# A change to a kernel

A Trainium2 kernel in raw Bass. Each change is traced through the code before it is run; then its result is given, and at the end why.

## The inputs

From the reference program:

~~~python
kernel_name = 'mk_xattn_ffn_d2_seqx_r2_54a787'
~~~

The reference program's inputs, by name, type and shape:

~~~text
x: float32 [2, 2048, 512]
ctx_1024: float32 [2, 128, 512]
itok_BxS_0_511: int32 [2, 2048]
L0_xattn_Wq: float32 [512, 512]
L0_xattn_Wkv: float32 [1024, 512]
L0_xattn_Wo: float32 [512, 512]
L0_ffn_rhs: float32 [512, 512]
L1_xattn_in_proj_weight: float32 [1536, 512]
L1_xattn_in_proj_bias: float32 [1536]
L1_xattn_out_w: float32 [512, 512]
L1_xattn_out_b: float32 [512]
L1_ffn_w_switch: float32 [512, 8]
L1_ffn_b_switch: float32 [8]
L1_ffn_w1: float32 [8, 512, 2048]
L1_ffn_b1: float32 [8, 2048]
L1_ffn_w2: float32 [8, 2048, 512]
L1_ffn_b2: float32 [8, 512]
~~~

## The kernel

This version passes the check below. Parts that the changes do not touch are left out, as marked.

~~~python
import numpy as np
import concourse.bass as bass
from concourse import mybir
from contextlib import ExitStack
P = 128
B, S, D = 2, 2048, 512
T = B * S
KEYS = 128
H, HD = 16, 32
KC = D // P
HPC = H // KC
SUP = 512
NSUB = SUP // P
NSUP = T // SUP
NSUP_B = NSUP // B
NT = T // P
E, F = 8, 2048
CAP = T // 2 // E
RT = CAP // P
NU, UF = 4, F // 4
UC = UF // P
LOOKBACK = 3
ROW = D + 4
EPS = 1e-5
SCALE = HD ** -0.5
HIDE = -1e30
MAGIC = 1.5 * 2.0 ** 23
NOWHERE = 1 << 20
UNITS = KC * NSUB
ROWS_BUF = 4
LAG = 3
XT_AT = (3, 4, 5, 6)
Q_AT = (7, 9, 13, UNITS)
PV_AT = tuple(NSUB * (m + 1) + LAG for m in range(KC - 1)) + (UNITS,)
TAIL_STEP = (2, 1)
def tail_at(layer, j):
    return 9 + TAIL_STEP[layer] * j
def build(nc, x, ctxT, segT, seg, wq0, wkv0, wo0, rhs, wqkv1, bq1, bk1, bv1, wo1, bo1,
          wsw, bsw, w1, b1, w2, b2, out):
    fp32, bf16, f32r = mybir.dt.float32, mybir.dt.bfloat16, mybir.dt.float32r
    i32, u32 = mybir.dt.int32, mybir.dt.uint32
    ALU, ACT, AX = mybir.AluOpType, mybir.ActivationFunctionType, mybir.AxisListType
    x2_dram = nc.dram_tensor("x2_scratch", [T, D], fp32, kind="Internal").ap()
    slots_dram = nc.dram_tensor("slots_scratch", [E * CAP, ROW], fp32, kind="Internal").ap()
    x_tiles = x.rearrange("(n p) d -> n p d", p=P)
    x2_tiles = x2_dram.rearrange("(n p) d -> n p d", p=P)
# ... lines 47 to 49 left out
    with ctx:
        attn = ExitStack()
        ctx.enter_context(attn)
        def keep(name, shape, dt):
            return ctx.enter_context(nc.sbuf_tensor(name, shape, dt))
        def sb(name, shape, dt):
            return attn.enter_context(nc.sbuf_tensor(name, shape, dt))
        def sem(name):
            return ctx.enter_context(nc.semaphore(name))
        ident = keep("ident", [P, P], fp32)
        eps_half = keep("eps_half", [P, 8], fp32)
        moments = keep("moments", [P, NSUB, 6], fp32)
# ... lines 62 to 71 left out
        w_stage = sb("w_stage", [P, KC, D], fp32)
        xa = sb("xa", [P, NSUB, D], fp32)
        xb = sb("xb", [P, NSUB, D], fp32)
        xT_hi, xT_lo = sb("xT_hi", [P, KC, SUP], f32r), sb("xT_lo", [P, KC, SUP], f32r)
        qT_hi, qT_lo = sb("qT_hi", [P, KC, SUP], f32r), sb("qT_lo", [P, KC, SUP], f32r)
        prow = sb("prow", [P, ROWS_BUF, HPC * KEYS], fp32)
# ... lines 78 to 132 left out
        kT0 = xs[:, 1:3, 0:D].rearrange("p a (c n) -> p a c n", c=2)
        ctxT_sb = xa[:, 0:2, :].rearrange("p a (c n) -> p (a c) n", c=2)
        kT = (kT0, kT1)
        attn.close()
        moe = ExitStack()
        ctx.enter_context(moe)
        def mb(name, shape, dt):
            return moe.enter_context(nc.sbuf_tensor(name, shape, dt))
        NR = NU
# ... lines 142 to 150 left out
        y_sb = mb("y_sb", [P, RT, D], fp32)
        e_moments = mb("e_moments", [P, RT, 6], fp32)
        e_mean_var = mb("e_mean_var", [P, RT, 2], fp32)
        e_var_eps = mb("e_var_eps", [P, RT], fp32)
        e_rstd = mb("e_rstd", [P, RT], fp32)
        tok_id = mb("tok_id", [P, RT], u32)
        banks = [ctx.enter_context(nc.psum_tensor(f"bank{i}", [P, 512], fp32)) for i in range(8)]
        row_bank, pT_bank = banks[0:2], banks[2:4]
        ctx_bank, tail_bank = banks[4], banks[5]
        counts = tail_bank[:, 2 * NSUB * E:(3 * NSUB + 1) * E]
        g_bank = banks[6:8]
        hb_bank, y_bank, tt_bank = banks[0:2], banks[2:4], banks[4:6]
        ld_w = {n: sem("ld_" + n) for n in
                ("ctx", "wk0", "wv0", "wk1", "wv1", "wq0", "wo0", "wq1", "wo1", "rhs", "small", "bv", "bo")}
        consts_ready, pool_step, dve_step = sem("consts_ready"), sem("pool_step"), sem("dve_step")
        bias_scaled, tail_free = sem("bias_scaled"), sem("tail_free")
        k_done, k_evac, v_done, v_evac = sem("k_done"), sem("k_evac"), sem("v_done"), sem("v_evac")
        kd_hi_done, kd_done = sem("kd_hi_done"), sem("kd_done")
        wq_hi_done, wq_done, wo_hi_done, wo_done = (sem("wq_hi_done"), sem("wq_done"),
# ... lines 170 to 177 left out
        stats, aggr, rstd_step, rstd_done, xn_done = (sem("stats"), sem("aggr"), sem("rstd_step"),
                                                      sem("rstd_done"), sem("xn_done"))
        xT_done, xT_hi_done, xT_lo_done = sem("xT_done"), sem("xT_hi_done"), sem("xT_lo_done")
        q_done, q_hi_done, q_lo_done = sem("q_done"), sem("q_hi_done"), sem("q_lo_done")
        rows_done, max_done, exp_done = sem("rows_done"), sem("max_done"), sem("exp_done")
        total_done, inv_done, norm_done = sem("total_done"), sem("inv_done"), sem("norm_done")
        pT_done, pT_evac, pv_done = sem("pT_done"), sem("pT_evac"), sem("pv_done")
# ... lines 185 to 206 left out
        SMALL = [(seg_col[:, :], segT), (bq_sb[:, :], bq1), (bk_sb[:, :], bk1),
                 (wsw_sb[:, :, :], wsw.rearrange("(k p) n -> p k n", p=P)), (bsw_sb[:, :], bsw), (b1_sb[:, :], b1)]
        ROUTE_STEPS = 22
        def bodies(engine, L, emit, loads=False):
            if L == 0:
                emit(L, -1, True, False, False, 0)
                emit(L, 0, True, True, False, 0)
            else:
                emit(L, 0, True, True, True, 0)
            with engine.Fori(1, NSUP_B - 1) as i:
                emit(L, i, True, True, True, 0)
            emit(L, NSUP_B - 1, True, True, True, 0)
            with engine.Fori(NSUP_B, NSUP - 1 - loads) as i:
                emit(L, i, True, True, True, 1)
            if loads:
                emit(L, NSUP - 2, True, True, True, 1)
            emit(L, NSUP - 1, L == 0, True, True, 1)
            if L == 1:
                emit(L, NSUP, False, False, True, 1)
        def at(i, value):
            return isinstance(i, int) and i == value
        def layers(L, i):
            return (1 if at(i, NSUP - 1) else L), (0 if at(i, 0) else L)
        X2_FIRST = 16 * E * RT // NSUB
        PLAIN_FIRST = 16
        PLAIN_ALL = PLAIN_FIRST + 16 * NT
        def mm3(out, a_hi, a_lo, b_hi, b_lo, start, stop):
            nc.tensor.matmul(out, a_hi, b_hi, start=start, stop=False)
            nc.tensor.matmul(out, a_hi, b_lo, start=False, stop=False)
            return nc.tensor.matmul(out, a_lo, b_hi, start=False, stop=stop)
        def wait(e, s, v):
            if not isinstance(v, int) or v > 0:
                e.wait_ge(s, v)
        def wait_apart(e, s, v):
            wait(e, s, v)
            e.sem_inc(met, 1)
        def cols128(n):
            return slice(n * P, (n + 1) * P)
        block = ctx.enter_context(nc.Block())
        @block.sync
        def _(sp):
            def load(dst, src, s):
                sp.dma_start(dst, src).then_inc(s, 16)
            def chunked(w):
                return w.rearrange("(k p) n -> p k n", p=P)
# ... lines 252 to 271 left out
            def load_xa(L, i, j):
                wait(sp, xT_done, NSUB * (NSUP * L + i - 1) + j + 1)
                if L == 1:
                    sp.wait_ge(x2_store[j], X2_FIRST + 16 * (i + 1))
                load(xa[:, j, :], (x_tiles, x2_tiles)[L][NSUB * i + j, :, :], xa_load[j])
            def load_xb(L, i, j):
                wait(sp, res_done, NSUB * (NSUP * L + i - 1) + j + 1)
                load(xb[:, j, :], (x_tiles, x2_tiles)[L][NSUB * i + j, :, :], xb_load[j])
            def body(L, i, front, middle, tail, batch):
                FL, TL = layers(L, i)
# ... lines 282 to 326 left out
            def rows_load(e):
                wait(sp, e_T, RT * e)
                for r in range(RT):
                    load(tokn[:, r, :], slot_tiles[RT * e + r, :, 0:D], tokn_load)
            def result_loads(e):
                wait(sp, e_yout, RT * e)
                for r in range(RT):
                    load(tok[:, r, :], slot_tiles[RT * e + r, :, :], tok_load)
                load(b2_sb[:, :], b2[bass.ds(e, 1), :].to_broadcast([P, D]), b2_load)
            def unit_loads(e, u):
                wait(sp, e_h, UC * (NU * (e - 1) + u + 1))
                load(w1_raw[:, u, :, :], w1_u[e, u, :, :, :], w_load[0][u])
                wait(sp, w_lo_done, NU * (e - 1) + u + 1)
                load(w2_raw[:, u, :, :], w2_u[e, u, :, :, :], w_load[1][u])
            def expert(e, more):
                for u in range(NU):
                    unit_loads(e, u)
                if more:
                    rows_load(e + 1)
                result_loads(e)
# ... lines 347 to 352 left out
        def _(pool):
            g = nc.gpsimd
            steps = [0]
            def step(ins):
                steps[0] += 1
                ins.then_inc(pool_step, 1)
                pool.wait_ge(pool_step, steps[0])
# ... lines 360 to 381 left out
            def inverse_root(ve, mv, r, ready, count, mid, mid_count, done):
                wait_apart(pool, ready, count)
                g.tensor_scalar(ve[:, :], mv[:, :, 1], EPS, 0.0, ALU.add, ALU.add).then_inc(mid, 1)
                pool.wait_ge(mid, mid_count)
                n = ve.shape[1]
                g.tensor_tensor(r[:, :], ve[:, :], eps_half[:, 0:n], ALU.pow).then_inc(done, 1)
            def body(L, i, front, middle, tail, batch):
                n, nf, nb = NSUP * L + i, NSUP * L + i + 1, NSUP * L + i - 1
                FL, TL = layers(L, i)
                def bias_xb(j):
                    pool.wait_ge(xb_load[j], 16 * (nb + 1))
                    g.tensor_tensor(xb[:, j, :], xb[:, j, :], bo_sb[:, :], ALU.add).then_inc(xb_biased, 1)
                def normalise(u):
                    pool.wait_ge(inv_done, UNITS * n + u + 1)
                    pu = prow[:, u % ROWS_BUF, :].rearrange("p (g k) -> p g k", g=HPC)
                    g.tensor_tensor(pu, pu, inv[:, u % ROWS_BUF, :].unsqueeze(2).to_broadcast([P, HPC, KEYS]),
                                    ALU.mult).then_inc(norm_done, 1)
# ... lines 399 to 424 left out
            def roots(e):
                inverse_root(e_var_eps, e_mean_var, e_rstd, e_aggr, RT * (e + 1), e_rstd_step, e + 1, e_rstd_done)
            def scatter(e):
                for r in range(RT):
                    wait_apart(pool, e_yout, RT * e + r + 1)
                    pool.indirect_dma_start(
                        out, bass.IndirectOffsetOnAxis(ap=tok_id[:, r:r + 1], axis=0),
                        y_sb[:, r, :], None, bounds_check=T - 1, oob_is_err=False).then_inc(y_store, 16)
# ... lines 433 to 440 left out
        def _(act):
            a = nc.scalar
            def k_copy(L):
                for m in range(KC):
                    act.wait_ge(k_done, KC * L + m + 1)
                    bank = g_bank[m % 2][:, 0:B * KEYS]
                    if L == 0:
                        a.activation(kT[L][:, m // 2, m % 2, :], bank, ACT.Copy).then_inc(k_evac, 1)
                    else:
                        a.activation(kT[L][:, m // 2, m % 2, :], bank, ACT.Identity, bias=bk_sb[:, m:m + 1]).then_inc(k_evac, 1)
            def k_high(L, b):
                act.wait_ge(k_evac, KC * (L + 1))
                if L == 0:
                    act.wait_ge(consts_ready, 2)
                else:
                    act.wait_ge(rows_done, UNITS * NSUP_B * (b + 1))
                for g in range(HPC):
                    rows = slice(HD * g, HD * (g + 1))
                    a.activation(kd_hi[rows, b, :, cols128(g)].rearrange("p (a c) n -> p a c n", c=2),
                                 kT[L][rows, :, :, b * KEYS:(b + 1) * KEYS],
                                 ACT.Copy).then_inc(kd_hi_done, 1)
# ... lines 462 to 471 left out
            def body(L, i, front, middle, tail, batch):
                n, nf, nb = NSUP * L + i, NSUP * L + i + 1, NSUP * L + i - 1
                FL, TL = layers(L, i)
                def exps(u):
                    act.wait_ge(max_done, UNITS * n + u + 1)
                    wait(act, pT_done, UNITS * n + u + 1 - ROWS_BUF)
                    for g in range(HPC):
                        e = a.activation(prow[:, u % ROWS_BUF, cols128(g)], row_bank[u % 2][:, cols128(g)], ACT.Exp,
                                         bias=neg_max[:, u % ROWS_BUF, g:g + 1],
                                         accum_out=sums[:, u % ROWS_BUF, g:g + 1])
                    e.then_inc(exp_done, 1)
                def probs_copy(u):
                    m, j = divmod(u, NSUB)
                    act.wait_ge(pT_done, UNITS * n + u + 1)
                    if j == 0:
                        wait(act, pv_done, KC * n + m - 1)
                    a.activation(probs[:, HPC * (m % 2):HPC * (m % 2 + 1), cols128(j)],
                                 pT_bank[u % 2][:, :].rearrange("p (g t) -> p g t", g=HPC),
                                 ACT.Copy).then_inc(pT_evac, 1)
                def x_high(j):
                    act.wait_ge(xT_done, NSUB * nf + j + 1)
                    wait(act, q_done, KC * nf)
                    a.activation(xT_hi[:, :, cols128(j)], tail_bank[:, :].rearrange("p (k t) -> p k t", k=KC),
                                 ACT.Copy).then_inc(xT_hi_done, 1)
                def q_high(m):
                    act.wait_ge(q_done, KC * nf + m + 1)
                    if FL == 0:
                        a.activation(qT_hi[:, m, :], g_bank[m % 2][:, :], ACT.Copy).then_inc(q_hi_done, 1)
                    else:
                        a.activation(qT_hi[:, m, :], g_bank[m % 2][:, :], ACT.Identity,
                                     bias=bq_sb[:, m:m + 1]).then_inc(q_hi_done, 1)
                def c_high(m):
                    act.wait_ge(pv_done, KC * n + m + 1)
                    wait(act, o_done, NSUB * n)
                    a.activation(cT_hi[:, m, :], ctx_bank[:, :], ACT.Copy).then_inc(c_hi_done, 1)
                def integers(j):
                    act.wait_ge(f_round, NSUB * nb + j + 1)
                    a.activation(zb[:, :], xn[:, j, :], ACT.Identity, bias=minus_magic[:, 0:1]).then_inc(f_z, 1)
                def integers_copy(j):
                    act.wait_ge(f_zT, NSUB * nb + j + 1)
                    a.activation(zT[:, :, :], tail_bank[:, 0:D // 2].bitcast(bf16).rearrange("p (k t) -> p k t", k=KC),
                                 ACT.Copy).then_inc(f_zT_evac, 1)
                def route_copy(j):
                    act.wait_ge(r_T, NSUB * (i - 1) + j + 1)
                    a.activation(xrT[:, :, :], tail_bank[:, :].rearrange("p (k t) -> p k t", k=KC),
                                 ACT.Copy).then_inc(r_T_evac, 1)
                def logits_bias(j):
                    act.wait_ge(r_log, NSUB * (i - 1) + j + 1)
                    a.activation(logT[:, cols128(j)], tail_bank[0:E, 0:P], ACT.Identity,
                                 bias=bsw_sb[:, 0:1]).then_inc(r_log_evac, 1)
                for u in range(UNITS + 1):
                    if middle and u >= LAG:
                        probs_copy(u - LAG)
                    if middle and u < UNITS:
                        exps(u)
                    for j in range(NSUB):
                        if tail and TL == 1 and u == tail_at(1, j) + 1:
                            logits_bias(j)
                        if tail and u == tail_at(TL, j):
                            (integers_copy, route_copy)[TL](j)
                        if tail and TL == 0 and u == tail_at(0, j) - 1:
                            integers(j)
                        if front and u == XT_AT[j]:
                            x_high(j)
                    for m in range(KC):
# ... lines 537 to 562 left out
            def split_high(e, u):
                c = NU * e + u
                act.wait_ge(w_load[1][u], 16 * (e + 1))
                wait(act, e_y, c - 1)
                a.activation(w2_hi[:, u % 2, :, :], w2_raw[:, u, :, :], ACT.Copy).then_inc(w_hi_done, 1)
            def hidden(e, u):
                c = NU * e + u
                for f in range(UC):
                    act.wait_ge(e_h, UC * c + f + 1)
                    if f == 0:
                        wait(act, e_hlo, c - 1)
                    a.activation(hid[:, u % 2, f, :], hb_bank[f % 2][:, 0:CAP], ACT.Relu,
                                 bias=b1_sb[:, bass.ds(c * UC + f, 1)]).then_inc(e_relu, 1)
                act.wait_ge(e_relu, UC * (c + 1))
                wait(act, e_y, c - 1)
                a.activation(h_hi[:, u % 2, :, :], hid[:, u % 2, :, :], ACT.Copy).then_inc(e_hhi, 1)
            def rows_copy(e):
                for r in range(RT):
                    act.wait_ge(e_T, RT * e + r + 1)
                    a.activation(tT[:, :, cols128(r)], tt_bank[r][:, :].rearrange("p (k t) -> p k t", k=KC),
                                 ACT.Copy).then_inc(e_T_evac, 1)
# ... lines 584 to 587 left out
            def expert(e, more):
                for u in range(NU):
                    hidden(e, u)
                    if u < NU - 1:
                        split_high(e, u + 1)
                    elif more:
                        rows_copy(e + 1)
                        split_high(e + 1, 0)
# ... lines 596 to 600 left out
        def _(dve):
            v = nc.vector
            steps = [0]
            def step(ins):
                steps[0] += 1
                ins.then_inc(dve_step, 1)
                dve.wait_ge(dve_step, steps[0])
            def v_copy(L):
                for b in range(B):
                    dve.wait_ge(v_done, B * L + b + 1)
                    if L == 0:
                        v.tensor_copy(v_sb[:, L, b, :], row_bank[b][:, :]).then_inc(v_evac, 1)
                    else:
                        v.tensor_tensor(v_sb[:, L, b, :], row_bank[b][:, :], bv_sb, ALU.add).then_inc(v_evac, 1)
            def k_low(L, b):
                for g in range(HPC):
                    rows = slice(HD * g, HD * (g + 1))
                    dve.wait_ge(kd_hi_done, HPC * (B * L + b) + g + 1)
                    v.tensor_tensor(kd_lo[rows, b, :, cols128(g)].rearrange("p (a c) n -> p a c n", c=2),
                                    kT[L][rows, :, :, b * KEYS:(b + 1) * KEYS],
                                    kd_hi[rows, b, :, cols128(g)].bitcast(fp32).rearrange("p (a c) n -> p a c n", c=2),
                                    ALU.subtract).then_inc(kd_done, 1)
            v.memset(kd_lo[:, :, :, :].bitcast(fp32), 0.0).then_inc(dve_step, 1)
            steps[0] += 1
            dve.wait_ge(consts_ready, 3)
            v.tensor_copy(identb[:, :], ident[:, :]).then_inc(dve_consts, 1)
            dve.wait_ge(dve_step, steps[0])
            k_low(0, 0)
# ... lines 629 to 656 left out
            def moments_means(n_rows, mom, mv, s1, s2, n):
                for j in range(n_rows):
                    wait_apart(dve, s1, n_rows * n + j + 1)
                    v.bn_aggr(mv[:, j, :], mom[:, j, :]).then_inc(s2, 1)
            def body(L, i, front, middle, tail, batch):
                n, nf, nb = NSUP * L + i, NSUP * L + i + 1, NSUP * L + i - 1
                FL, TL = layers(L, i)
                def row_max(u):
                    dve.wait_ge(rows_done, UNITS * n + u + 1)
                    v.tensor_reduce(neg_max[:, u % ROWS_BUF, :],
                                    row_bank[u % 2][:, :].rearrange("p (g k) -> p g k", g=HPC), AX.X, ALU.max,
                                    negate=True).then_inc(max_done, 1)
                def row_sums(u):
                    b = u % ROWS_BUF
                    dve.wait_ge(exp_done, UNITS * n + u + 1)
                    if L == 0:
                        at_last = prow[:, b, :].rearrange("p (g k) -> p g k", g=HPC)[:, :, KEYS - 1]
                        tile = bass.ds(i * NSUB + u % NSUB, 1)
                        v.scalar_tensor_tensor(totals[:, b, :], at_last, more[:, tile], sums[:, b, :],
                                               ALU.mult, ALU.add).then_inc(total_done, 1)
                        v.tensor_scalar(at_last, at_last, times[:, tile], 0.0, ALU.mult, ALU.add)
                        dve.wait_ge(total_done, UNITS * i + u + 1)
                        v.reciprocal(inv[:, b, :], totals[:, b, :]).then_inc(inv_done, 1)
                    else:
                        v.reciprocal(inv[:, b, :], sums[:, b, :]).then_inc(inv_done, 1)
                def normalise(j):
                    if j == 0:
                        dve.wait_ge(rstd_done, nf + 1)
                    v.tensor_scalar(xa[:, j, :], xa[:, j, :], mean_var[:, j, 0:1], rstd[:, j:j + 1],
                                    ALU.subtract, ALU.mult).then_inc(xn_done, 1)
                def x_low(j):
                    dve.wait_ge(xT_hi_done, NSUB * nf + j + 1)
                    v.tensor_tensor(xT_lo[:, :, cols128(j)], tail_bank[:, :].rearrange("p (k t) -> p k t", k=KC),
                                    xT_hi[:, :, cols128(j)].bitcast(fp32), ALU.subtract).then_inc(xT_lo_done, 1)
                def c_low(m):
                    dve.wait_ge(c_hi_done, KC * n + m + 1)
                    v.tensor_tensor(cT_lo[:, m, :], ctx_bank[:, :], cT_hi[:, m, :].bitcast(fp32),
                                    ALU.subtract).then_inc(c_lo_done, 1)
                def tail_norm(j):
                    if j == 0:
                        dve.wait_ge(t_rstd_done, nb + 1)
                        if TL == 1:
                            dve.wait_ge(plain_store, PLAIN_FIRST + 16 * NSUB * (i - 1))
                    v.tensor_scalar(xn[:, j, :], xs[:, j, 0:D], t_mean_var[:, j, 0:1], t_rstd[:, j:j + 1],
                                    ALU.subtract, ALU.mult).then_inc(txn_done, 1)
                def quantise(j):
                    c = 4 * (NSUB * nb + j)
                    dve.wait_ge(txn_done, NSUB * nb + j + 1)
                    v.tensor_reduce(amax[:, j:j + 1], xn[:, j, :], AX.X, ALU.max,
                                    apply_absolute_value=True).then_inc(f_step, 1)
                    dve.wait_ge(f_step, c + 1)
                    v.tensor_scalar(lscale[:, j:j + 1], amax[:, j:j + 1], 1e-12,
                                    float(np.float32(1) / np.float32(127)), ALU.max, ALU.mult).then_inc(f_step, 1)
                    dve.wait_ge(f_step, c + 2)
                    v.reciprocal(linv[:, j:j + 1], lscale[:, j:j + 1]).then_inc(f_step, 1)
                    dve.wait_ge(f_step, c + 3)
                    v.tensor_scalar(xn[:, j, :], xn[:, j, :], linv[:, j:j + 1], -127.0,
                                    ALU.mult, ALU.max).then_inc(f_step, 1)
                    dve.wait_ge(f_step, c + 4)
                    v.tensor_scalar(xn[:, j, :], xn[:, j, :], 127.0, MAGIC, ALU.min, ALU.add).then_inc(f_round, 1)
                def dequantise(j):
                    dve.wait_ge(f_acc, NSUB * nb + j + 1)
                    v.scalar_tensor_tensor(xn[:, j, :], tail_bank[:, :], lscale[:, j:j + 1], rscale[:, :],
                                           ALU.mult, ALU.mult).then_inc(f_deq, 1)
                count = [0]
                def link(ins):
                    count[0] += 1
                    ins.then_inc(r_step, 1)
                    dve.wait_ge(r_step, ROUTE_STEPS * (i - 1) + count[0])
                def mark(ins):
                    count[0] += 1
                    ins.then_inc(r_step, 1)
                def choose():
                    dve.wait_ge(r_lt, i)
                    v.tensor_copy(logits[:, :, :], tail_bank[:, 0:NSUB * E].rearrange("p (j e) -> p j e", e=E))\
                        .then_inc(r_lt_evac, 1)
                    wait_apart(dve, r_lt_evac, i)
# ... lines 734 to 765 left out
                def plain(j):
                    v.scalar_tensor_tensor(xn[:, j, :], xn[:, j, :], scale_t[:, j:j + 1], xs[:, j, 0:D],
                                           ALU.mult, ALU.add).then_inc(r_plain, 1)
                def window_ends():
                    dve.wait_ge(seg_load, 16 * (i + 2))
                    v.tensor_scalar(seg_f[:, :], seg_row[:, :], 0.0, float(KEYS - 1 + LOOKBACK),
                                    ALU.max, ALU.min).then_inc(hide_step, 1)
                    dve.wait_ge(hide_step, 2 * (i + 1) + 1)
                    v.tensor_scalar(seg_f[:, :], seg_f[:, :], key_num[:, 0:1], LOOKBACK / 2,
                                    ALU.subtract, ALU.subtract).then_inc(hide_step, 1)
                def distances():
                    dve.wait_ge(hide_step, 2 * (i + 2))
                    v.tensor_tensor(seg_f[:, :], seg_f[:, :], seg_f[:, :], ALU.mult).then_inc(hide_wide, 1)
                def hide():
                    dve.wait_ge(hide_wide, i + 2)
                    wait(dve, rows_done, UNITS * (i + 1))
                    v.tensor_scalar(hideT[:, :], seg_f[:, :], (LOOKBACK / 2 + 0.1) ** 2, HIDE,
                                    ALU.is_gt, ALU.mult).then_inc(hide_done, 1)
                def q_low(m):
                    dve.wait_ge(q_hi_done, KC * nf + m + 1)
                    if FL == 0:
                        v.tensor_tensor(qT_lo[:, m, :], g_bank[m % 2][:, :], qT_hi[:, m, :].bitcast(fp32),
                                        ALU.subtract).then_inc(q_lo_done, 1)
                    else:
                        v.scalar_tensor_tensor(qT_lo[:, m, :], g_bank[m % 2][:, :], bq_sb[:, m:m + 1],
                                               qT_hi[:, m, :].bitcast(fp32), ALU.add, ALU.subtract)\
                            .then_inc(q_lo_done, 1)
                def residual(j):
                    dve.wait_ge(o_done, NSUB * nb + j + 1)
                    if TL == 0:
                        dve.wait_ge(xb_load[j], 16 * (nb + 1))
                        dve.wait_ge(x2_store[j], X2_FIRST + 16 * nb)
                    else:
                        dve.wait_ge(xb_biased, NSUB * (i - 1) + j + 1)
                        dve.wait_ge(xs_free, i)
                    v.tensor_tensor(xs[:, j, 0:D], g_bank[j % 2][:, :], xb[:, j, :], ALU.add).then_inc(res_done, 1)
                for u in range(UNITS + 1):
                    if middle and u < UNITS:
                        row_max(u)
                    if front and FL == 0 and u == UNITS - 1:
                        hide()
                    if middle and u:
                        row_sums(u - 1)
                    if tail and 1 <= u <= NSUB:
                        residual(u - 1)
                    if front and u == 0:
                        for j in range(NSUB):
                            dve.wait_ge(xa_load[j], 16 * (nf + 1))
                            v.bn_stats(moments[:, j, :], xa[:, j, :]).then_inc(stats, 1)
                    if front and u == 0:
                        moments_means(NSUB, moments, mean_var, stats, aggr, nf)
                    if tail and 2 <= u < 2 + NSUB:
                        j = u - 2
                        dve.wait_ge(res_done, NSUB * nb + j + 1)
                        v.bn_stats(t_moments[:, j, :], xs[:, j, 0:D]).then_inc(t_stats, 1)
                    if tail and u == 1 + NSUB:
                        moments_means(NSUB, t_moments, t_mean_var, t_stats, t_aggr, nb)
                    if front and FL == 0 and u == 1:
                        window_ends()
                    if front and u == 2:
                        normalise(0)
                    if front and u == 2:
                        normalise(1)
                    if front and u == 3:
                        normalise(2)
                    if front and u == 4:
                        normalise(3)
                    if front and FL == 0 and u == 6:
                        distances()
                    for j in range(NSUB):
                        if front and u == XT_AT[j] + 1:
                            x_low(j)
                    for m in range(KC):
                        if middle and m < KC - 1 and u == PV_AT[m] + 1:
                            c_low(m)
                        if front and m < KC - 1 and u == Q_AT[m] + 1:
                            q_low(m)
                    for j in range(NSUB):
                        if tail and TL == 0 and u == tail_at(0, j) + 1:
                            dequantise(j)
                        if tail and u == tail_at(TL, j) - 2:
                            tail_norm(j)
                            if TL == 0:
                                quantise(j)
                    if tail and TL == 1 and u == 14:
                        choose()
                    if tail and TL == 1 and u == 16:
                        place_tokens()
                    if L == 0 and at(i, NSUP - 1) and u == 0:
                        dve.wait_ge(wq_hi_done, 2)
# ... lines 856 to 858 left out
                        k_low(1, 0)
                    if L == 1 and at(i, 0) and u == 4:
                        k_low(1, 1)
                    if L == 1 and at(i, 0) and u == 7:
                        dve.wait_ge(wo_hi_done, 2)
                        v.tensor_tensor(wo_lo[:, :, :], w_stage[:, :, :], wo_hi[:, :, :].bitcast(fp32),
                                        ALU.subtract).then_inc(wo_done, 1)
                if front:
                    q_low(KC - 1)
                if middle:
                    c_low(KC - 1)
                if tail and TL == 1:
                    for j in range(NSUB):
                        plain(j)
                if L == 1 and at(i, 0):
                    dve.wait_ge(f_deq, NT)
                    dve.sem_inc(tail_free, 1)
                    dve.sem_inc(plain_store, PLAIN_FIRST)
            bodies(dve, 0, body)
            bodies(dve, 1, body)
            def split_low(e, u):
                dve.wait_ge(w_hi_done, NU * e + u + 1)
                v.tensor_tensor(w2_lo[:, u % 2, :, :], w2_raw[:, u, :, :], w2_hi[:, u % 2, :, :].bitcast(fp32),
                                ALU.subtract).then_inc(w_lo_done, 1)
            def rows_norm(e):
                dve.wait_ge(tokn_load, 16 * RT * (e + 1))
                for r in range(RT):
                    v.bn_stats(e_moments[:, r, :], tokn[:, r, :]).then_inc(e_stats, 1)
                moments_means(RT, e_moments, e_mean_var, e_stats, e_aggr, e)
                dve.wait_ge(e_rstd_done, e + 1)
                for r in range(RT):
                    v.tensor_scalar(tokn[:, r, :], tokn[:, r, :], e_mean_var[:, r, 0:1], e_rstd[:, r:r + 1],
                                    ALU.subtract, ALU.mult).then_inc(e_xn, 1)
            def hidden_low(e, u):
                c = NU * e + u
                dve.wait_ge(e_hhi, c + 1)
                wait(dve, e_y, c - 1)
                v.tensor_tensor(h_lo[:, u % 2, :, :], hid[:, u % 2, :, :], h_hi[:, u % 2, :, :].bitcast(fp32),
                                ALU.subtract).then_inc(e_hlo, 1)
            def results(e):
                dve.wait_ge(e_y, NU * (e + 1))
                dve.wait_ge(b2_load, 16 * (e + 1))
                dve.wait_ge(tok_load, 16 * RT * (e + 1))
                wait(dve, y_store, 16 * RT * e)
                for r in range(RT):
                    v.tensor_tensor(y_sb[:, r, :], y_bank[r][:, :], b2_sb[:, :], ALU.add).then_inc(e_yb, 1)
                v.tensor_copy(tok_id[:, :], tok[:, :, D].bitcast(i32)).then_inc(e_id, 1)
                for r in range(RT):
                    dve.wait_ge(e_yb, RT * e + r + 1)
                    v.scalar_tensor_tensor(y_sb[:, r, :], y_sb[:, r, :], tok[:, r, D + 1:D + 2], tok[:, r, 0:D],
                                           ALU.mult, ALU.add).then_inc(e_yout, 1)
# ... lines 910 to 913 left out
            def expert(e, more):
                for u in range(NU):
                    hidden_low(e, u)
                    if u < NU - 1:
                        split_low(e, u + 1)
                    elif more:
                        split_low(e + 1, 0)
                    if more and u == 1:
                        rows_norm(e + 1)
                results(e)
# ... lines 924 to 928 left out
        def _(pe):
# ... lines 930 to 953 left out
            def body(L, i, front, middle, tail, batch):
                n, nf, nb = NSUP * L + i, NSUP * L + i + 1, NSUP * L + i - 1
                FL, TL = layers(L, i)
                def scores(u):
                    m, j = divmod(u, NSUB)
                    bank = row_bank[u % 2][:, :]
                    if u == 0:
                        pe.wait_ge(q_lo_done, KC * (n + 1))
                        pe.wait_ge(kd_done, HPC * (B * L + batch + 1))
                        if L == 0:
                            pe.wait_ge(hide_done, i + 1)
                    wait(pe, exp_done, UNITS * n + u - 1)
                    mm = mm3(bank, qT_hi[:, m, cols128(j)], qT_lo[:, m, cols128(j)],
                             kd_hi[:, batch, m, :], kd_lo[:, batch, m, :], True, L == 1)
                    if L == 0:
                        mm = t.matmul(bank.rearrange("p (g k) -> p g k", g=HPC), hideT[:, cols128(j)],
                                      identb[:, :].unsqueeze(1).to_broadcast([P, HPC, KEYS]),
                                      start=False, stop=True)
                    mm.then_inc(rows_done, 1)
                def probs_transpose(u):
                    pe.wait_ge(norm_done, UNITS * n + u + 1)
                    wait(pe, pT_evac, UNITS * n + u - 1)
                    for g in range(HPC):
                        mm = t.transpose(pT_bank[u % 2][:, cols128(g)], prow[:, u % ROWS_BUF, cols128(g)], ident[:, :])
                    mm.then_inc(pT_done, 1)
                def weighted(m):
                    pe.wait_ge(pT_evac, UNITS * n + NSUB * (m + 1))
                    wait(pe, c_lo_done, KC * n + m)
                    for g in range(HPC):
                        h = HPC * m + g
                        mm = t.matmul(ctx_bank[HD * g:HD * (g + 1), :], v_sb[:, L, batch, HD * h:HD * (h + 1)],
                                      probs[:, h % (2 * HPC), :], start=True, stop=True, tile_position=(0, HD * g))
                    mm.then_inc(pv_done, 1)
                def x_transpose(j):
                    pe.wait_ge(xn_done, NSUB * nf + j + 1)
                    if j:
                        pe.wait_ge(xT_lo_done, NSUB * nf + j)
                    for k in range(KC):
                        mm = t.transpose(tail_bank[:, cols128(k)], xa[:, j, cols128(k)], ident[:, :])
                    mm.then_inc(xT_done, 1)
                def project_q(m):
                    if m == 0:
                        pe.wait_ge(wq_done, FL + 1)
                        pe.wait_ge(xT_lo_done, NSUB * (nf + 1))
                    if m < 2 and tail:
                        pe.wait_ge(res_done, NSUB * nb + 3 + m)
                    elif m < 2 and middle:
                        pe.wait_ge(q_lo_done, KC * n + 3 + m)
                    elif m >= 2:
                        pe.wait_ge(q_lo_done, KC * nf + m - 1)
                    for k in range(KC):
                        mm = mm3(g_bank[m % 2][:, :], wq_hi[:, k, cols128(m)], wq_lo[:, k, cols128(m)],
                                 xT_hi[:, k, :], xT_lo[:, k, :], k == 0, k == KC - 1)
                    mm.then_inc(q_done, 1)
                def project_out(j):
                    if j == 0:
                        pe.wait_ge(wo_done, TL + 1)
                        pe.wait_ge(c_lo_done, KC * nb + KC - 1)
                    if j < 2 and middle:
                        pe.wait_ge(q_lo_done, KC * n + 3 + j)
                    elif j < 2:
# ... lines 1015 to 1017 left out
                    for k in range(KC):
                        if j == 0 and k == KC - 1:
                            pe.wait_ge(c_lo_done, KC * (nb + 1))
                        mm = mm3(g_bank[j % 2][:, :], cT_hi[:, k, cols128(j)], cT_lo[:, k, cols128(j)],
                                 wo_hi[:, k, :], wo_lo[:, k, :], k == 0, k == KC - 1)
                    mm.then_inc(o_done, 1)
                def int8_transpose(j):
                    pe.wait_ge(f_z, NSUB * nb + j + 1)
                    if j:
                        pe.wait_ge(f_deq, NSUB * nb + j)
                    bank = tail_bank[:, 0:D // 2].bitcast(bf16)
                    for k in range(KC):
                        mm = t.transpose(bank[:, cols128(k)], zb[:, cols128(k)], identb[:, :])
                    mm.then_inc(f_zT, 1)
                def int8_product(j):
                    pe.wait_ge(f_zT_evac, NSUB * nb + j + 1)
                    for k in range(KC):
                        mm = t.matmul(tail_bank[:, :], zT[:, k, :], rq[:, k, :], start=(k == 0), stop=(k == KC - 1))
                    mm.then_inc(f_acc, 1)
                def route_transpose(j):
                    pe.wait_ge(txn_done, NSUB * nb + j + 1)
                    if j:
                        pe.wait_ge(r_log_evac, NSUB * (i - 1) + j)
                    else:
                        pe.wait_ge(tail_free, i)
                    for k in range(KC):
                        mm = t.transpose(tail_bank[:, cols128(k)], xn[:, j, cols128(k)], ident[:, :])
                    mm.then_inc(r_T, 1)
                def route_logits(j):
                    pe.wait_ge(r_T_evac, NSUB * (i - 1) + j + 1)
                    for k in range(KC):
                        mm = t.matmul(tail_bank[0:E, 0:P], wsw_sb[:, k, :], xrT[:, k, :],
                                      start=(k == 0), stop=(k == KC - 1))
                    mm.then_inc(r_log, 1)
                def logits_transpose():
                    wait_apart(pe, r_log_evac, NSUB * i)
                    for j in range(NSUB):
                        mm = t.transpose(tail_bank[:, E * j:E * (j + 1)], logT[:, cols128(j)], ident[0:E, 0:E])
                    mm.then_inc(r_lt, 1)
                def route_counts():
                    pe.wait_ge(r_hot, i)
                    for j in range(NSUB + 1):
                        for k in range(min(j, NSUB - 1) + 1):
                            full_tile = k < j
                            mm = t.matmul(counts[:, E * j:E * (j + 1)], (onesb if full_tile else upto)[:, :],
                                          onehot[:, k, :], start=(k == 0), stop=(k == min(j, NSUB - 1)))
                    mm.then_inc(r_cum, 1)
                for u in range(UNITS):
                    if middle:
                        scores(u)
                    if middle and u >= LAG:
                        probs_transpose(u - LAG)
                    for j in range(NSUB):
                        if tail and u == tail_at(TL, j) + 1:
                            (int8_product, route_logits)[TL](j)
                    if tail and u < NSUB:
                        project_out(u)
                    for j in range(NSUB):
                        if front and u == XT_AT[j]:
                            x_transpose(j)
                    for j in range(NSUB):
                        if tail and u == tail_at(TL, j):
                            (int8_transpose, route_transpose)[TL](j)
                    for m in range(KC):
                        if front and u == Q_AT[m]:
                            project_q(m)
                    for m in range(KC):
                        if middle and u == PV_AT[m]:
                            weighted(m)
                    if tail and TL == 1 and u == 13:
                        logits_transpose()
                    if tail and TL == 1 and u == 15:
                        route_counts()
                if middle:
                    probs_transpose(UNITS - LAG)
                if tail and TL == 0:
                    int8_product(NSUB - 1)
                if middle:
                    probs_transpose(UNITS - 2)
                if front:
                    project_q(KC - 1)
                if middle:
                    probs_transpose(UNITS - 1)
                    weighted(KC - 1)
            bodies(pe, 0, body)
            bodies(pe, 1, body)
            def rows_transpose(e):
                for r in range(RT):
                    pe.wait_ge(e_xn, RT * e + r + 1)
                    wait(pe, e_T_evac, RT * (e - 1) + r + 1)
                    for k in range(KC):
                        mm = t.transpose(tt_bank[r][:, cols128(k)], tokn[:, r, cols128(k)], ident[:, :])
                    mm.then_inc(e_T, 1)
            def hidden(e, u):
                c = NU * e + u
                pe.wait_ge(w_load[0][u], 16 * (e + 1))
                if u == 0:
                    pe.wait_ge(e_T_evac, RT * (e + 1))
                for f in range(UC):
                    wait(pe, e_relu, UC * c + f - 1)
                    for k in range(KC):
                        mm = t.matmul(hb_bank[f % 2][:, 0:CAP], w1_raw[:, u, k, cols128(f)], tT[:, k, :],
                                      start=(k == 0), stop=(k == KC - 1))
                    mm.then_inc(e_h, 1)
            def second(e, u):
                c = NU * e + u
                pe.wait_ge(w_lo_done, c + 1)
                pe.wait_ge(e_hlo, c + 1)
                if u == 0:
                    wait(pe, e_yb, RT * e)
                for r in range(RT):
                    for f in range(UC):
                        mm = mm3(y_bank[r][:, :], h_hi[:, u % 2, f, cols128(r)], h_lo[:, u % 2, f, cols128(r)],
                                 w2_hi[:, u % 2, f, :], w2_lo[:, u % 2, f, :],
                                 u == 0 and f == 0, u == NU - 1 and f == UC - 1)
                mm.then_inc(e_y, 1)
            def expert(e, more):
                for u in range(1, NU):
                    hidden(e, u)
                    second(e, u - 1)
                if more:
                    rows_transpose(e + 1)
                    hidden(e + 1, 0)
                second(e, NU - 1)
# ... lines 1142 to 1147 left out
def kernel(x, ctx_1024, itok_BxS_0_511, L0_xattn_Wq, L0_xattn_Wkv, L0_xattn_Wo, L0_ffn_rhs,
# ... lines 1149 to 1152 left out
    def lay(a):
        return np.ascontiguousarray(np.asarray(a))
    def chunks(v):
        return lay(np.asarray(v).reshape(-1, P).T)
# ... lines 1157 to 1172 left out
    args = {n: nc.dram_tensor("in_" + n, a.shape, mybir.dt.from_np(a.dtype), kind="ExternalInput").ap()
            for n, a in arrays.items()}
    out = nc.dram_tensor("out", [T, D], mybir.dt.float32, kind="ExternalOutput").ap()
# ... lines 1176 to 1179 left out
~~~

## The check

Each version is built for the chip and then run in the instruction-level simulator with its race detector on. The run must end, and the outputs must be finite and agree with the reference within bounds. A version can fail by a data race, a semaphore race, a deadlock, NaN or inf, wrong values, a read of memory that it has not written, or a refusal by the build. The simulator fills memory that was never written with NaN and refuses most reads of bytes that still belong to an earlier tile. The race detector takes semaphore waits and drains, with what follows from them, as order. Queue order serves between TensorE's matmuls and transposes, except in the row-tile case below; on another engine it does not order a compute instruction's write after an earlier compute instruction's read, whatever the distance. It also counts as data races, when nothing orders them, two engines on one PSUM bank and 32-partition quadrant, reads included; two matmuls from different row tiles of one tiling mode into one bank and quadrant; and two Pool instructions in which different Q7 cores both read or both write the same 16 partitions, the cores being counted from each operand's start partition. A wait on an engine's compute instruction covers its earlier compute instructions. Most reads of SBUF or PSUM bytes last written under another tensor's name are refused, padding included.

## Change 1, to the kernel above

~~~diff
--- before.py
+++ after.py
@@ -30,11 +30,11 @@
 ROWS_BUF = 4
 LAG = 3
 XT_AT = (3, 4, 5, 6)
-Q_AT = (7, 9, 13, UNITS)
+Q_AT = (8, 10, 13, UNITS)
 PV_AT = tuple(NSUB * (m + 1) + LAG for m in range(KC - 1)) + (UNITS,)
-TAIL_STEP = (2, 1)
+TAIL_FROM, TAIL_STEP = (10, 9), (2, 1)
 def tail_at(layer, j):
-    return 9 + TAIL_STEP[layer] * j
+    return TAIL_FROM[layer] + TAIL_STEP[layer] * j
 def build(nc, x, ctxT, segT, seg, wq0, wkv0, wo0, rhs, wqkv1, bq1, bk1, bv1, wo1, bo1,
           wsw, bsw, w1, b1, w2, b2, out):
     fp32, bf16, f32r = mybir.dt.float32, mybir.dt.bfloat16, mybir.dt.float32r
@@ -157,6 +157,7 @@
         banks = [ctx.enter_context(nc.psum_tensor(f"bank{i}", [P, 512], fp32)) for i in range(8)]
         row_bank, pT_bank = banks[0:2], banks[2:4]
         ctx_bank, tail_bank = banks[4], banks[5]
+        x_bank = (tail_bank, ctx_bank)
         counts = tail_bank[:, 2 * NSUB * E:(3 * NSUB + 1) * E]
         g_bank = banks[6:8]
         hb_bank, y_bank, tt_bank = banks[0:2], banks[2:4], banks[4:6]
@@ -491,7 +492,7 @@
                 def x_high(j):
                     act.wait_ge(xT_done, NSUB * nf + j + 1)
                     wait(act, q_done, KC * nf)
-                    a.activation(xT_hi[:, :, cols128(j)], tail_bank[:, :].rearrange("p (k t) -> p k t", k=KC),
+                    a.activation(xT_hi[:, :, cols128(j)], x_bank[j % 2][:, :].rearrange("p (k t) -> p k t", k=KC),
                                  ACT.Copy).then_inc(xT_hi_done, 1)
                 def q_high(m):
                     act.wait_ge(q_done, KC * nf + m + 1)
@@ -686,7 +687,7 @@
                                     ALU.subtract, ALU.mult).then_inc(xn_done, 1)
                 def x_low(j):
                     dve.wait_ge(xT_hi_done, NSUB * nf + j + 1)
-                    v.tensor_tensor(xT_lo[:, :, cols128(j)], tail_bank[:, :].rearrange("p (k t) -> p k t", k=KC),
+                    v.tensor_tensor(xT_lo[:, :, cols128(j)], x_bank[j % 2][:, :].rearrange("p (k t) -> p k t", k=KC),
                                     xT_hi[:, :, cols128(j)].bitcast(fp32), ALU.subtract).then_inc(xT_lo_done, 1)
                 def c_low(m):
                     dve.wait_ge(c_hi_done, KC * n + m + 1)
@@ -806,13 +807,18 @@
                         hide()
                     if middle and u:
                         row_sums(u - 1)
+                    for j in range(NSUB):
+                        if front and u == XT_AT[j] + 1:
+                            x_low(j)
+                    for j in range(NSUB):
+                        if front and u == (2, 2, 3, 4)[j]:
+                            normalise(j)
                     if tail and 1 <= u <= NSUB:
                         residual(u - 1)
                     if front and u == 0:
                         for j in range(NSUB):
                             dve.wait_ge(xa_load[j], 16 * (nf + 1))
                             v.bn_stats(moments[:, j, :], xa[:, j, :]).then_inc(stats, 1)
-                    if front and u == 0:
                         moments_means(NSUB, moments, mean_var, stats, aggr, nf)
                     if tail and 2 <= u < 2 + NSUB:
                         j = u - 2
@@ -822,19 +828,8 @@
                         moments_means(NSUB, t_moments, t_mean_var, t_stats, t_aggr, nb)
                     if front and FL == 0 and u == 1:
                         window_ends()
-                    if front and u == 2:
-                        normalise(0)
-                    if front and u == 2:
-                        normalise(1)
-                    if front and u == 3:
-                        normalise(2)
-                    if front and u == 4:
-                        normalise(3)
                     if front and FL == 0 and u == 6:
                         distances()
-                    for j in range(NSUB):
-                        if front and u == XT_AT[j] + 1:
-                            x_low(j)
                     for m in range(KC):
                         if middle and m < KC - 1 and u == PV_AT[m] + 1:
                             c_low(m)
@@ -843,7 +838,7 @@
                     for j in range(NSUB):
                         if tail and TL == 0 and u == tail_at(0, j) + 1:
                             dequantise(j)
-                        if tail and u == tail_at(TL, j) - 2:
+                        if tail and u == NSUB + 3 + TAIL_STEP[TL] * j:
                             tail_norm(j)
                             if TL == 0:
                                 quantise(j)
@@ -865,6 +860,8 @@
                                         ALU.subtract).then_inc(wo_done, 1)
                 if front:
                     q_low(KC - 1)
+                if tail and TL == 0:
+                    dequantise(NSUB - 1)
                 if middle:
                     c_low(KC - 1)
                 if tail and TL == 1:
@@ -986,10 +983,10 @@
                     mm.then_inc(pv_done, 1)
                 def x_transpose(j):
                     pe.wait_ge(xn_done, NSUB * nf + j + 1)
-                    if j:
-                        pe.wait_ge(xT_lo_done, NSUB * nf + j)
+                    if j >= 2:
+                        pe.wait_ge(xT_lo_done, NSUB * nf + j - 1)
                     for k in range(KC):
-                        mm = t.transpose(tail_bank[:, cols128(k)], xa[:, j, cols128(k)], ident[:, :])
+                        mm = t.transpose(x_bank[j % 2][:, cols128(k)], xa[:, j, cols128(k)], ident[:, :])
                     mm.then_inc(xT_done, 1)
                 def project_q(m):
                     if m == 0:
@@ -1075,12 +1072,12 @@
                     for j in range(NSUB):
                         if front and u == XT_AT[j]:
                             x_transpose(j)
-                    for j in range(NSUB):
-                        if tail and u == tail_at(TL, j):
-                            (int8_transpose, route_transpose)[TL](j)
                     for m in range(KC):
                         if front and u == Q_AT[m]:
                             project_q(m)
+                    for j in range(NSUB):
+                        if tail and u == tail_at(TL, j):
+                            (int8_transpose, route_transpose)[TL](j)
                     for m in range(KC):
                         if middle and u == PV_AT[m]:
                             weighted(m)
@@ -1091,13 +1088,16 @@
                 if middle:
                     probs_transpose(UNITS - LAG)
                 if tail and TL == 0:
-                    int8_product(NSUB - 1)
+                    int8_transpose(NSUB - 1)
                 if middle:
                     probs_transpose(UNITS - 2)
                 if front:
                     project_q(KC - 1)
                 if middle:
                     probs_transpose(UNITS - 1)
+                if tail and TL == 0:
+                    int8_product(NSUB - 1)
+                if middle:
                     weighted(KC - 1)
             bodies(pe, 0, body)
             bodies(pe, 1, body)
~~~

### Trace

1. The diff, hunk by hunk.
- `Q_AT` goes from (7, 9, 13, 16) to (8, 10, 13, 16). `TAIL_FROM` puts layer 0's tail at 10, 12, 14, 16; layer 1 stays at 9, 10, 11, 12.
- `x_bank = (tail_bank, ctx_bank)`, that is banks 5 and 4.
- ACT `x_high` and DVE `x_low` read `x_bank[j % 2]`.
- The DVE loop issues `x_low` and `normalise` earlier, before `residual`; `moments_means` merges into one `if`.
- `tail_norm` is written at `NSUB + 3 + TAIL_STEP[TL] * j`; `dequantise(NSUB - 1)` moves after the loop.
- PE `x_transpose` writes `x_bank[j % 2]`; its wait on `xT_lo_done` becomes `NSUB * nf + j - 1`, for j >= 2 only.
- PE `project_q` moves ahead of the tail transposes; `int8_transpose(3)` and `int8_product(3)` move to the body's end.

2. Tail schedule, layer 0. PE transposes at u = 10, 12, 14 and, since its loop ends at 15, once after the loop. Products run at 11, 13, 15 and at the end. ACT runs `integers` at 9, 11, 13, 15 and copies at 10, 12, 14, 16; its loop reaches 16. DVE runs `tail_norm` at 7, 9, 11, 13 and dequantises at 11, 13, 15 and after the loop. Each index occurs exactly once. For layer 1 `tail_norm` gives 7, 8, 9, 10, equal to the old `tail_at - 2`. The counts close.

3. Can the new end of the body deadlock? `int8_transpose(3)` waits for `f_z` (ACT u = 15) and three `f_deq` (DVE u = 15, after the product at PE u = 15). `integers_copy(3)` on ACT at u = 16 comes after `probs_copy(13)`, whose `probs_transpose(13)` PE issues just before `int8_transpose(3)`. `int8_product(3)` then needs only that copy. DVE's final `dequantise(3)` precedes the L = 1, i = 0 wait `f_deq, NT`. No cycle is seen in the printed lines; the end of the ACT body is left out.

4. Does the next body's `x_transpose(0)` overwrite tail_bank before `dequantise(3)` has read it? It waits for `xn_done`, from DVE `normalise(0)` at the next u = 2, which is issued after `dequantise(3)`. A wait on an engine's compute instruction covers its earlier compute instructions, so this closes.

5. The moved DVE blocks. `x_low(0)` at u = 4 now precedes `residual(3)`. It needs `x_high(0)` and PE's `x_transpose(0)` at u = 3, after `project_out(3)`. Part of `project_out`'s waits is left out; the printed `g_bank[j % 2]` reuse calls for `residual(1)`, at DVE u = 2, which is already issued. `normalise(0)` at u = 2 needs the root of the statistics issued at u = 0. No cycle follows from these lines.

6. tail_bank within a body: the last transpose there is j = 2 at u = 5. `project_q(0)` at u = 8 waits `xT_lo_done, NSUB * (nf + 1)`, all four, ahead of the tail's first use at u = 9 or 10. Closed.

7. Reuse inside x_bank: j = 2 waits `NSUB * nf + 1`, so `x_low(0)` is finished with bank 5. j = 3 waits `NSUB * nf + 2`, so `x_low(1)` is finished with bank 4. `x_low` waits for its `x_high`, so both readers are covered.

8. ctx_bank at entry: may `x_transpose(1)` at u = 4 overwrite the context of the previous body? With a tail, `project_out(0)` at u = 0 waits `c_lo_done, KC * (nb + 1)`, so all four `c_low`, and through them `c_high`, are done. With i = 0 of layer 0 there is no earlier context; the previous `x_low(3)` is covered by body -1's `project_q(0)`. Closed, apart from the unseen setup.

9. ctx_bank at exit: is `weighted(0)` held until `x_high(3)` and `x_low(3)` have read bank 4? `PV_AT[0] = 4 * 1 + 3 = 7`. `x_transpose(3)` is at PE u = 6. Take L = 0, i = 0: n = 0, nf = 1, front and middle true. PE's waits between the two:
- u = 7, `scores(7)`: `exp_done` >= 6, so `exps(5)`, at ACT u = 5. `x_high(3)` is at ACT u = 6.
- u = 7, `probs_transpose(4)`: `norm_done` >= 5, from `inv_done` >= 5, from `row_sums(4)` at DVE u = 5; `x_low(3)` is at DVE u = 7. Its `pT_evac` wait is for 3.
- `weighted(0)`: `pT_evac` >= 4, from `probs_copy(3)`. In the ACT loop at u = 6, `probs_copy(u - LAG)` is issued before `x_high(3)`, so this increment says nothing of `x_high(3)`.
- `weighted(0)`: `wait(pe, c_lo_done, KC * n + m)` is 0 here and is skipped. For n = 1 it is 4, the earlier super-tile's count.

10. Does another PE wait cover it? The full `xT_lo_done` wait (8 for nf = 1) sits in `project_q(0)`. With the old `Q_AT[0] = 7` it was issued at u = 7 ahead of `weighted`; with 8 it comes one step after. No tail work of PE falls at u = 7, since its tail transposes start at 9 or 10. `x_transpose(3)` itself waits only for `xT_lo_done` >= 6. Nothing printed orders the readers.

11. Consequence: `weighted(0)` writes `ctx_bank[HD * g:HD * (g + 1), :]` for g = 0 to 3, all 128 partitions and 512 columns of bank 4, with `start=True`. ACT `x_high(3)` and DVE `x_low(3)` read the same bytes. The Trainium skill's PSUM page says that two engines on one bank and quadrant collide, and that the hardware does not arbitrate. The pair is unordered in every body with front and middle, so the fault does not depend on a rare edge.

12. Could the semaphores also be met wrongly? `xT_lo_done` and `xT_hi_done` each have one producing engine with unchanged totals of four per body, and the f_ counts are unchanged. No separate semaphore fault shows. Operands keep their dtype and shape: fp32 transposes into a [128, 512] bank, no new allocation.

13. Weighing: the schedule changes at the tail close by steps 2 to 6. The certain fault is `weighted(0)` against `x_high(3)` and `x_low(3)` on bank 4, first met in layer 0, body 0. Corrupted x values could follow, but the detector should report the unordered accesses first. The forecast is a data race.

Verdict before the run: it fails with a data race (chance of passing: 4 in 100).

### Result

The version failed with a data race.

~~~text
PsumBankConflict: PSUM bank conflict (core 0): PE WRITE(bank4) and the earlier Activation READ(bank4) both use PSUM bank 4, partitions 0-31, and nothing orders them: the earlier instruction is Activation instruction #62 and engine PE is only synchronized with Activation instructions through #57.
Prior Instruction I-1991 : ACT Activation wait:S[q_done]>=4 out=[dt.float32r@xT_hi_set+384:[[2048, 128], [512, 4], [1, 128]]] in=[dt.float32@bank4_set:[[512, 128], [1, 512]], 0, 1, 0] func=ActivationFunctionType.Copy  update:S[xT_hi_done]++1
Current Instruction I-7789 :  PE Matmult wait:S[pT_evac]>=4 out=[dt.float32@bank4_set:[[512, 32], [1, 512]]] in=[dt.float32@probs_set:[[4096, 128], [1, 512]], dt.float32@v_sb_set:[[2048, 128], [1, 32]]] start_tensor_calc=True stop_tensor_calc=True tile_size=(128, 32) tile_position=(0, 0) 
~~~

## Trying a fix

Steps 9 to 11 found it. `xT_hi_set+384` with `q_done` >= 4 is `x_high(3)` at nf = 1; `pT_evac` >= 4 on `bank4` is `weighted(0)` at n = 0. ACT is known only through #57, short of #62. `weighted(0)` itself needs the full `xT_lo_done` count.

~~~diff
--- before.py
+++ after.py
@@ -977,4 +977,6 @@
                     pe.wait_ge(pT_evac, UNITS * n + NSUB * (m + 1))
                     wait(pe, c_lo_done, KC * n + m)
+                    if front and m == 0:
+                        pe.wait_ge(xT_lo_done, NSUB * (nf + 1))
                     for g in range(HPC):
                         h = HPC * m + g
~~~

`x_low(3)` waits for `x_high(3)`, so the full count orders both readers before `weighted(0)`. At u = 7 the wait needs `x_low(3)`, behind `row_max(7)` and `row_sums(6)`; PE has already issued `scores(7)` and `x_transpose(3)`, so no cycle appears. No increment changes. The remaining risk is a hidden fault in the moved layer 0 tail, whose Pool and sync lines are left out; a pass is likely. Chance of passing: 83 in 100.

The patched version passed the check.

The run confirms that the added wait closes the conflict, and that no other fault that the check tests for stood behind it; the patched version was not run on a chip. The patch cures the fault: j = 3 uses `ctx_bank`, so the full count is what is needed. It keeps the two-bank scheme. `Q_AT[0]` back at 7 would instead put `project_q(0)`'s wait ahead of `weighted(0)`, though that was not run.

## Why change 1 failed

The deciding rule, from the message and the PSUM page, is that two engines on one bank and quadrant need an order. Before the change these reads used `tail_bank`, apart from `ctx_bank`. A chip could be harmed too, where the accesses overlap in time: the PSUM page says that colliding reads mostly return wrong data. The accesses also share bytes, so a write by `weighted(0)` that lands before a read replaces the transposed x that the read needs, even without a collision.

The trace in hindsight. Steps 9 and 10 decided it. Step 10 has one false phrase, "waits only for `xT_lo_done` >= 6": `x_transpose(3)` also waits for `xn_done` >= 4 + 3 + 1 = 8, from `normalise(3)` at DVE `u == 4`, which covers neither reader. The deciding counts of step 9 hold on recount. The message settles the ACT pair; the DVE pair with `x_low(3)` is traced but not named by it. Steps 3, 5 and 8 touch partly unseen bodies or setup. The patched version keeps the same tail schedule and passed, so the checker found no fault there.

To carry over. When a PSUM bank gains a second use, follow the last accesses of each use, on every engine, to the waits that come before the other use begins, those of earlier instructions on its engine included, and check whether a wait that would cover them has been moved to after that point.
